# A change to a kernel

A Trainium2 kernel in raw Bass. Each change is traced through the code before it is run; then its result is given, and at the end why.

## The inputs

From the reference program:

~~~python
kernel_name = 'mk_conv_attn_hybrid_d2_conv_nchw128_r2_04ec46'
~~~

The reference program's inputs, by name, type and shape:

~~~text
x: float32 [8, 64, 32, 32]
L0_conv_offset_w: float32 [18, 64, 3, 3]
L0_conv_offset_b: float32 [18]
L0_conv_weight: float32 [64, 64, 3, 3]
L0_conv_bias: float32 [64]
L1_attn_w_q: float32 [1024, 64]
L1_attn_w_k: float32 [1024, 64]
L1_attn_w_v: float32 [1024, 64]
L1_attn_w_o: float32 [64, 1024]
L1_ffn_sigma: float32 [16]
L1_ffn_phi: float32 [2048, 16]
L1_ffn_M_u: float32 [4, 3, 64, 64]
L1_ffn_M_phi_plus: float32 [4, 16, 64, 64]
L1_ffn_M_phi_minus: float32 [4, 16, 64, 64]
L1_ffn_log_weights: float32 [4]
L1_ffn_gumbel: float32 [4]
~~~

## The kernel

This version passes the check below. Parts that the changes do not touch are left out, as marked.

~~~python
from contextlib import ExitStack
import numpy as np
import concourse.bass as bass
from concourse import mybir
F32 = mybir.dt.float32
BF16 = mybir.dt.bfloat16
F32R = mybir.dt.float32r
I32 = mybir.dt.int32
ALU = mybir.AluOpType
ACT = mybir.ActivationFunctionType
AX = mybir.AxisListType
P = 128
B, C, H, W = 8, 64, 32, 32
S = H * W
G = B // 2
NT = S // P
# ... lines 17 to 21 left out
HEADS, E = 16, 64
# ... lines 23 to 31 left out
    def __init__(self, eng, sem, base=0):
        self.eng, self.sem, self.base, self.n = eng, sem, base, 0
# ... lines 34 to 37 left out
def wait_apart(eng, sem, value, apart):
    eng.wait_ge(sem, value)
    eng.sem_inc(apart, 1)
def open_memory(nc, ctx, stage):
    def sb(name, shape, dt=F32):
        return ctx.enter_context(nc.sbuf_tensor(f"{stage}_{name}", shape, dt))
    def ps(name, shape, dt=F32):
        return ctx.enter_context(nc.psum_tensor(f"{stage}_{name}", shape, dt))
    def sem(name):
        return ctx.enter_context(nc.semaphore(f"{stage}_{name}"))
    return sb, ps, sem
def offsets_stage(nc, m, d):
    with ExitStack() as ctx:
        sb, ps, sem = open_memory(nc, ctx, "offsets")
# ... lines 52 to 64 left out
        offS = sb("offS", [36, S])
# ... lines 66 to 81 left out
        s_dve = sem("dve")
        s_apart = sem("apart")
# ... lines 84 to 108 left out
        with nc.Block() as block:
            @block.sync
            def _(sp):
# ... lines 112 to 119 left out
                sp.dma_start(m.ident[:, :], d.ident).then_inc(s_const, 16)
# ... lines 121 to 144 left out
            def _(dve):
                do = Chain(dve, s_dve)
# ... lines 147 to 158 left out
                do(dve.tensor_tensor(dev[:, :], mv[:, :, 0], mean[:, :], ALU.subtract))
                do(dve.tensor_tensor(dev[:, :], dev[:, :], dev[:, :], ALU.mult))
                do(dve.tensor_tensor(var[:, :], mv[:, :, 1], dev[:, :], ALU.add))
                dve.sem_inc(s_sq, 1)
                dve.wait_ge(s_avg, 2)
                do(dve.tensor_scalar(var[:, :], psA[:, G:2 * G], GN_EPS, None, ALU.add))
# ... lines 165 to 169 left out
                with dve.Fori(0, G) as g:
                    step = Chain(dve, s_dve, g * N + do.n)
                    dve.wait_ge(s_pixps, 3 * g + 3)
                    dve.tensor_scalar(xpad[:, 1:H + 1, 1:W + 1], m.X[:, g, :].rearrange("p (h w) -> p h w", h=H),
                                      mean[:, bass.ds(g, 1)], rstd[:, bass.ds(g, 1)], ALU.subtract,
                                      ALU.mult).then_inc(s_xpad, 1)
                    dve.wait_ge(s_offT, g + 1)
                    step(dve.tensor_tensor(at[:, :, :, :, :].rearrange("p t b k y -> p (t b k y)"),
                                           psT[:, 0:NT * 36],
                                           base[:, :, :, :].rearrange("p t b o -> p (t b o)"), ALU.add))
# ... lines 180 to 186 left out
                    step(dve.tensor_tensor(f_, f_, ab_, ALU.subtract))
                    step(dve.tensor_scalar(f_, f_, float(H - 1), None, ALU.min))
                    step(dve.tensor_tensor(far_, a_, f_, ALU.subtract))
                    step(dve.tensor_scalar(near_, far_, -1.0, 1.0, ALU.mult, ALU.add))
# ... lines 191 to 197 left out
                    step(dve.scalar_tensor_tensor(
                        out=idxf[:, g, :, :, :].rearrange("p t b k -> p (t b k)"),
                        in0=fl[:, :, :, :, 0].rearrange("p t b k -> p (t b k)"), scalar=float(HP),
                        in1=fl[:, :, :, :, 1].rearrange("p t b k -> p (t b k)"), op0=ALU.mult, op1=ALU.add))
                    assert step.n == N
                do = Chain(dve, s_dve, G * N + do.n)
                flat = idxf[:, :, :, :, :].rearrange("p g t b k -> p (g t b k)")
                do(dve.tensor_tensor(flat, flat, rowbase[:, :], ALU.add))
                do(dve.tensor_copy(m.IDX[:, :, :, :].rearrange("p n b k -> p (n b k)"), flat))
            @block.tensor
            def _(pe):
# ... lines 209 to 214 left out
                with pe.Fori(0, G) as g:
# ... lines 216 to 224 left out
                    for n in range(NCH):
# ... lines 226 to 228 left out
                        ins = pe.transpose(psP[0:w, n // 4, (n % 4) * P:(n % 4) * P + P], flat[:, n * P:n * P + w],
                                           m.ident[:, :])
# ... lines 231 to 234 left out
                    wait_apart(pe, s_offread, g + 1, s_apart)
                    for t in range(NT):
                        ins = pe.transpose(psT[:, 36 * t:36 * t + 36], offS[:, P * t:P * t + P], m.ident[0:36, 0:36])
                    ins.then_inc(s_offT, 1)
            @block.scalar
            def _(act):
# ... lines 241 to 243 left out
                with act.Fori(0, G) as g:
# ... lines 245 to 248 left out
                    for k, w, n in ((0, 4, P), (1, 4, P), (2, 1, P), (2, 1, PIX - (NCH - 1) * P)):
# ... lines 250 to 254 left out
                        ins = act.activation(pixT[0:n, first:first + w, :].rearrange("p a b -> p (a b)"),
                                             psP[0:n, k, (first % 4) * P:(first % 4 + w) * P], ACT.Copy)
                        if k < 2 or n < P:
                            ins.then_inc(s_pixT, 1)
def deform_stage(nc, m, d):
    with ExitStack() as ctx:
        sb, ps, sem = open_memory(nc, ctx, "deform")
# ... lines 262 to 299 left out
        s_dve = sem("dve")
        s_apart = sem("apart")
# ... lines 302 to 323 left out
        with nc.Block() as block:
# ... lines 325 to 347 left out
            def _(pool):
                with pool.Fori(0, G * NT) as it:
                    for r in range(2):
                        wait_apart(pool, s_gfree[r], it + 1, s_apart)
                        pool.tensor_copy(idx[:, r, :], m.IDX[:, it, r, :]).then_inc(s_idx, 1)
                        wait_apart(pool, s_idx, 2 * it + r + 1, s_apart)
# ... lines 354 to 359 left out
            def _(dve):
# ... lines 361 to 363 left out
                dve.tensor_tensor(ws[:, 1, :, :], wf[:, :, :], ws[:, 0, :, :].bitcast(F32), ALU.subtract).then_inc(s_wh, 1)
                N = 8
                with dve.Fori(0, G) as g:
                    with dve.Fori(0, NT) as t:
                        for r in range(2):
                            it = g * NT + t
                            step = Chain(dve, s_dve, it * N + 2 * r)
# ... lines 371 to 374 left out
                            step(dve.tensor_tensor(half[:, :, :, :].rearrange("p k q c -> p k (q c)"),
                                                   gat[:, r, :, 0:2, :].rearrange("p k q c -> p k (q c)"),
                                                   gat[:, r, :, 2:4, :].rearrange("p k q c -> p k (q c)"), ALU.add))
                            dve.sem_inc(s_gfree[r], 1)
                            dve.wait_ge(s_smpT, 2 * it + r + 1)
                            dve.tensor_tensor(smp[:, r, :].rearrange("p (k c) -> p k c", k=K2), half[:, :, 0, :],
                                              half[:, :, 1, :], ALU.add).then_inc(s_smp, 1)
                        it = g * NT + t
                        step = Chain(dve, s_dve, it * N + 4)
# ... lines 384 to 387 left out
                        dve.sem_inc(s_apart, 1)
# ... lines 389 to 391 left out
                        step(dve.tensor_scalar(var[:, :], mv[:, :, 1], LN_EPS, None, ALU.add))
# ... lines 393 to 395 left out
                        for r in range(2):
                            ins = dve.tensor_scalar(xn[:, r, :], m.T[:, 2 * g + (r + 1), t, :], mv[:, r, 0:1], rstd[:, r:r + 1],
                                                    ALU.subtract, ALU.mult)
# ... lines 399 to 403 left out
                        dve.tensor_tensor(xt[:, :, C + 1:P], xn[:, :, 1:C], xt[:, :, 1:C].bitcast(F32),
                                          ALU.subtract).then_inc(s_xtl, 1)
                        dve.wait_ge(s_xh, it + 1)
                        dve.tensor_tensor(xT[C:P, :, :], psX[0:C, :, :], xT[0:C, :, :].bitcast(F32),
                                          ALU.subtract).then_inc(s_xT, 1)
            @block.tensor
            def _(pe):
                pe.wait_ge(s_w, 48)
                with pe.Fori(0, G * NT) as it:
                    for r in range(2):
# ... lines 414 to 416 left out
                        for k in range(5):
                            w = P if k < 4 else C
                            ins = pe.transpose(psT[0:w, r, k // 4, (k % 4) * P:(k % 4) * P + P],
                                               smp[:, r, k * P:k * P + w], m.ident[:, :])
# ... lines 421 to 427 left out
                        pe.matmul(psR[:, r, 0:C], xs[:, :], m.ident[:, C * r:C * r + C], start=False,
                                  stop=True).then_inc(s_res, 1)
                    wait_apart(pe, s_xn, it + 1, s_apart)
                    for r in range(2):
                        ins = pe.transpose(psX[0:C, r, :], xn[:, r, :], m.ident[:, :])
                    ins.then_inc(s_xnT, 1)
            @block.scalar
            def _(act):
                with act.Fori(0, G) as g:
                    with act.Fori(0, NT) as t:
                        it = g * NT + t
                        act.wait_ge(s_res, 2 * it + 2)
                        act.activation(xs[:, :], m.X[:, g, bass.ds(t * P, P)], ACT.Copy).then_inc(s_xs, 1)
                        for r in range(2):
# ... lines 442 to 444 left out
                            act.activation(smpT[:, r, 0:4, :].rearrange("p k n -> p (k n)"), psT[:, r, 0, :], ACT.Copy)
                            act.activation(smpT[0:C, r, 4, :], psT[0:C, r, 1, 0:P], ACT.Copy).then_inc(s_evac, 1)
                        for r in range(2):
                            n = it * 2 + r
                            act.wait_ge(s_res, n + 3)
                            act.activation(m.T[:, g * 2 + (r + 1), t, :], psR[:, r, 0:C], ACT.Copy).then_inc(s_out, 1)
                        act.wait_ge(s_var, it + 1)
                        act.activation(std[:, :], var[:, :], ACT.Sqrt).then_inc(s_std, 1)
# ... lines 453 to 464 stand in the diff
def half_steps(half):
# ... lines 466 to 481 stand in the diff
def reads_before(units, n, by_act):
    return sum((u[0] in BY_ACT) == by_act for _, _, u in units[:n])
ACT_AHEAD, DVE_AHEAD = reads_before(AHEAD, N_AHEAD, True), reads_before(AHEAD, N_AHEAD, False)
ACT_BODY, DVE_BODY = reads_before(ORDER, N_BODY, True), reads_before(ORDER, N_BODY, False)
def columns(step):
    tiles = STEPS[step]
    if len(tiles) == 1:
        width = S - P * tiles[0]
        lead = HB - width // 2 if width > HB else 0
        return lead, [(tiles[0], P * tiles[0], lead, lead + width)]
    if tiles[0] > tiles[1]:
        return P, [(tiles[0], S - 2 * P, 0, 2 * P), (tiles[1], P * tiles[1], 2 * P, 2 * P + S - P * tiles[1])]
    first = S - P * tiles[0]
    return 0, [(tiles[0], P * tiles[0], 0, first), (tiles[1], P * tiles[1], first, first + S - P * tiles[1])]
def by_bank(first, end):
# ... lines 497 to 502 stand in the diff
    NIT = B * HEADS // BODY_HEADS
    CB = HEADS // BODY_HEADS
    poff, pstep, ptot = {}, [], 0
    for tiles in STEPS:
        if tiles[0] % 4 == 3:
            ptot += P
        pstep.append(ptot)
        for j in tiles:
            poff[j] = ptot
            ptot += S - P * j
    with ExitStack() as ctx:
        sb, ps, sem = open_memory(nc, ctx, "attention")
        xb = sb("xb", [P, 2, S], F32R)
# ... lines 516 to 518 left out
        cosT = sb("cosT", [P, S])
        sinT = sb("sinT", [P, S])
        KA = sb("KA", [P, 4, S], F32R)
        QA = sb("QA", [P, 4, S], F32R)
        KB = sb("KB", [P, 4, S], F32R)
        QB = sb("QB", [P, 4, S], F32R)
        tA = sb("tA", [P, 2, HB])
        tB = sb("tB", [P, 2, HB])
        qk = sb("qk", [P, 2, HB])
        nat_h = sb("nat_h", [P, 4, HB], F32R)
        nat_l = sb("nat_l", [P, 4, HB], F32R)
        probs = sb("probs", [P, 2, S])
        probs_h = sb("probs_h", [P, ptot], F32R)
        probs_l = sb("probs_l", [P, ptot], F32R)
# ... lines 533 to 539 stand in the diff
        mask_b = sb("mask_b", [P, 2, P], BF16)
        wvd = yT[0:C, :, :].rearrange("p a (h n) -> p (a h) n", n=P)
        wv = tA[0:C, :, :].rearrange("p a (h n) -> p (a h) n", n=C)
        wod = tB[0:C, :, :].rearrange("p a (h n) -> p (a h) n", n=C)
        pss = ps("pss", [P, SLOTS, S])
        psY = ps("psY", [P, S])
        s_const = sem("const")
# ... lines 547 to 549 left out
        s_apart = sem("apart")
        s_in = [sem("in0"), sem("in1")]
        s_full = sem("full")
        s_act = sem("act")
        s_dve = sem("dve")
# ... lines 555 to 557 left out
        s_xt = [sem("xt0"), sem("xt1")]
        s_pv = sem("pv")
        s_lo = sem("lo")
        s_sum = sem("sum")
        s_H = sem("H")
        s_dup = sem("dup")
        s_low = sem("low")
# ... lines 565 to 571 stand in the diff
            def _(sp):
                sp.dma_start(wv[:, :, :], d.wv).then_inc(s_wv, 16)
                sp.dma_start(wod[:, :, :], d.wo).then_inc(s_wv, 16)
                sp.dma_start(cosT[:, :], d.cos).then_inc(s_const, 16)
                sp.dma_start(sinT[:, :], d.sin).then_inc(s_const, 16)
                sp.dma_start(mask_f[:, :, :], d.masks).then_inc(s_const, 16)
                sp.wait_ge(s_wv, 32)
                sp.wait_ge(s_const, 48)
            @block.tensor
            def _(pe):
                pe.wait_ge(s_diff, 3)
                for h in range(HEADS):
                    ins = pe.matmul(pss[:, 0, C * h:C * h + C], wvd[:, h, :], wod[:, h, :], start=True, stop=True)
                ins.then_inc(s_wvo, 1)
            @block.scalar
            def _(act):
                act.wait_ge(s_init, 2)
                act.wait_ge(s_wvo, 1)
                act.activation(wo[:, :, 0:E], pss[:, 0, :].rearrange("p (h e) -> p h e", h=HEADS), ACT.Copy).then_inc(s_wvo, 1)
# ... lines 591 to 601 left out
            def _(dve):
# ... lines 603 to 605 left out
                for n in range(2):
                    dve.tensor_tensor(wvd[:, :, C * n + 1:C * n + C], wv[:, :, 1:C],
                                      wv[:, :, 0:1].to_broadcast([C, HEADS, C - 1]), ALU.subtract).then_inc(s_diff, 1)
                for t in (QB, KB):
# ... lines 610 to 614 left out
                dve.tensor_copy(identb[:, :], m.ident[:, :]).then_inc(s_zero, 1)
                dve.wait_ge(s_const, 48)
                dve.tensor_copy(mask_b[:, :, :], mask_f[:, :, :]).then_inc(s_zero, 1)
                dve.sem_inc(s_lo, 2 + NS)
                dve.sem_inc(s_sum, 2)
                dve.sem_inc(s_H, 2)
                dve.sem_inc(s_T, 2)
        with nc.Block() as block:
            @block.sync
            def _(sp):
                def load(r, image, pair):
                    sp.dma_start(xb[:, r, :].bitcast(F32), d.xn[image]).then_inc(s_in[r], 16)
                    sp.dma_start(wt[:, r, :, :, :].rearrange("p s a n -> p (s a n)").bitcast(F32),
                                 d.wsplit[pair].rearrange("p s n -> p (s n)")).then_inc(s_in[r], 16)
                def copy(pp, r, done):
                    w, c = divmod(r, 2)
                    cols = slice(c * HB, (c + 1) * HB)
                    sp.wait_ge(s_H, done + r + 3)
                    for n in range(2):
                        rows, others = slice(E * n, E * n + E), slice(E * (1 - n), E * (1 - n) + E)
                        for dst in ((KA[rows, 2 * pp + n, cols], KB[rows, 2 * pp + n, cols]),
                                    (QA[rows, 2 * pp + n, cols], QA[others, 2 * pp + n, cols]))[w]:
                            sp.dma_start(dst.bitcast(F32), nat_h[rows, r, :].bitcast(F32)).then_inc(s_dup, 16)
                    sp.wait_ge(s_low, done + r + 1)
                    for n in range(2):
                        rows, others = slice(E * n, E * n + E), slice(E * (1 - n), E * (1 - n) + E)
                        if w == 0:
                            sp.dma_start(KA[others, 2 * pp + n, cols].bitcast(F32),
                                         nat_l[rows, r, :].bitcast(F32)).then_inc(s_dup, 16)
                        else:
                            sp.dma_start(QB[rows, 2 * pp + n, cols].bitcast(F32),
                                         nat_l[rows, r, :].bitcast(F32)).then_inc(s_ql, 16)
                def tokens(half, image):
                    tiles = slice(4 * half, 4 * half + 4)
                    sp.dma_start(xt[:, tiles, :].bitcast(F32), d.xt[image, :, tiles, :]).then_inc(s_xt[half], 16)
                load(0, 0, 0)
                for half in range(2):
                    tokens(half, 0)
                load(1, 0, 1)
                for r in range(4):
                    copy(0, r, 0)
# ... lines 656 to 665 stand in the diff
                            cc = c + (2 - pp)
                            load(pp, (b + cc // CB) % B, (cc % CB) * 2 + pp)
                    for half in range(2):
                        sp.wait_ge(s_pv, BODY_HEADS * NS * CB * b + (BODY_HEADS * NS * CB + HALF_STEPS[half][1] + 1))
                        tokens(half, (b + 1) % B)
                sp.wait_ge(s_in[0], 32 * NIT + 64)
                sp.wait_ge(s_in[1], 32 * NIT + 32)
                sp.wait_ge(s_dup, KQ_COPIES * (2 * NIT + 1))
                sp.wait_ge(s_ql, 64 * (2 * NIT + 1))
                for half in range(2):
                    sp.wait_ge(s_xt[half], 16 * B + 16)
            @block.tensor
            def _(pe):
                def unit(h, u, slot, it, head=None):
# ... lines 680 to 686 stand in the diff
                            pe.wait_ge(s_dup, KQ_COPIES * (2 * it + h // 2) + KQ_COPIES)
                            pe.wait_ge(s_ql, 64 * (2 * it + h // 2) + 64)
                            pe.wait_ge(s_act, it * ACT_BODY + (ACT_AHEAD + ROW_READ[h]))
                        for kt_, q0, c0, c1 in columns(j)[1]:
                            for a, (kt, qt) in enumerate(((KA, QA), (KB, QB))):
                                for p0, p1 in by_bank(c0, c1):
                                    pe.matmul(out[:, p0:p1], kt[:, h, P * kt_:P * kt_ + P],
                                              qt[:, h, q0 + p0 - c0:q0 + p1 - c0], start=(a == 0), stop=(a == 1))
                            d0 = c0 + P * kt_ - q0
                            ins = pe.matmul(out[:, d0:d0 + P], identb[:, :], mask_b[:, 1, :], start=False, stop=True,
                                            skip_group_check=True)
                    elif kind == "max":
                        if u == FIRST_MAX[h % 2]:
                            pe.wait_ge(s_dup, KQ_COPIES * (2 * it + (h + 1) // 2) + KQ_COPIES)
                        first = 0
                        for i in u[1:]:
                            width = (i + 1) * P
                            for p0, p1 in by_bank(first, first + width):
                                p1 = max(p1, p0 + 2 * P)
                                pe.matmul(out[:, p0:p1], QA[:, nh, i * P:(i + 1) * P], KA[:, nh, p0 - first:p1 - first],
                                          start=True, stop=True)
                            first += width
# ... lines 709 to 722 stand in the diff
                                                xb[:, pp, c * HB:(c + 1) * HB], start=(part == 0), stop=(part == 1))
                    elif kind == "out":
                        project(out, (h - 1) % 2, BODY_HEADS * it + h + 1, head)
                        return
                    ins.then_inc(s_full, 1)
                def project(out, buffer, count, head):
                    pe.wait_ge(s_y, count)
                    for t in range(NT):
                        ins = pe.matmul(out[:, t * P:t * P + E + 1], yT[:, buffer, t * P:(t + 1) * P], wo[:, head, :],
                                        start=True, stop=True)
                    ins.then_inc(s_full, 1)
                keys = [kt_ for tiles in STEPS for kt_ in tiles]
                last_key = [kt_ for kt_ in keys if kt_ < 4][-1], keys[-1]
                def pv(it, h, j, b=None):
                    pe.wait_ge(s_lo, BODY_HEADS * NS * it + NS * h + j + 3 + NS)
                    if j == 0 and (h >= 0):
                        pe.wait_ge(s_y, BODY_HEADS * it + h + 1)
# ... lines 740 to 742 left out
                    for kt_ in STEPS[j]:
                        q = poff[kt_] - P * kt_
                        for a, (cols, pr) in enumerate(((P, probs_h), (C, probs_l))):
                            for c0, c1 in by_bank(P * kt_, S):
# ... lines 747 to 752 left out
                def pv_due(it, n, place, b):
                    h, j, _ = ORDER[n]
                    if (j, place) in PV_AT:
                        step = PV_AT[j, place]
                        pv(it, h - (step < 0), step % NS, b)
                for n, (h, _, u) in enumerate(AHEAD):
                    if n >= SLOTS:
# ... lines 760 to 766 stand in the diff
                            pv(0, -1, j)
                with pe.Fori(0, B) as b:
                    with pe.Fori(0, CB) as c:
                        it = b * CB + c
                        for n, (h, j, u) in enumerate(ORDER):
                            pv_due(it, n, "before" if u[0] == "S" else None, b)
                            if n >= SLOTS:
                                by_act = ORDER[n - SLOTS][2][0] in BY_ACT
                                count = reads_before(ORDER, n - SLOTS, by_act) + 1
                                pe.wait_ge(s_act if by_act else s_dve,
                                           it * (ACT_BODY if by_act else DVE_BODY) + ((ACT_AHEAD if by_act else DVE_AHEAD) + count))
                            elif n == 0:
                                pe.wait_ge(s_act, it * ACT_BODY + ACT_AHEAD)
                                pe.wait_ge(s_dve, it * DVE_BODY + DVE_AHEAD)
                            unit(h, u, (N_AHEAD + n) % SLOTS, it, (BODY_HEADS * c + HEADS - 1) % HEADS if h == 0 else BODY_HEADS * c + (h - 1))
                            pv_due(it, n, "after" if u[0] == "S" else None, b)
                            pv_due(it, n, "end" if n + 1 == N_BODY or ORDER[n + 1][2][0] == "S" else None, b)
                for j in range(NS - PV_LAG, NS):
                    pv(NIT, -1, j)
                pe.wait_ge(s_act, NIT * ACT_BODY + ACT_AHEAD)
                pe.wait_ge(s_dve, NIT * DVE_BODY + DVE_AHEAD)
                project(pss[:, 0, :], 1, BODY_HEADS * NIT + 1, HEADS - 1)
            @block.scalar
            def _(act):
                def leave(it, h):
                    act.wait_ge(s_pv, BODY_HEADS * NS * it + NS * h + 2 * NS)
                    act.activation(yT[:, h % 2, :], psY[:, :], ACT.Copy).then_inc(s_y, 1)
                def unit(h, u, slot, n, it):
                    nh = (h + 1) % BODY_HEADS
                    if u[0] == "S":
                        j = u[1]
                        width = widths(j)
                        lead, _ = columns(j)
                        act.wait_ge(s_full, n + 1)
                        act.wait_ge(s_lo, BODY_HEADS * NS * it + NS * h + j + 1 + NS)
                        act.activation(probs[:, j % 2, 0:width], pss[:, slot, lead:lead + width], ACT.Exp,
                                       scale=float(E) ** -0.5)
                        act.wait_ge(s_pv, BODY_HEADS * NS * it + NS * h + j + 1)
                        act.activation(probs_h[:, pstep[j]:pstep[j] + width], pss[:, slot, lead:lead + width], ACT.Exp,
                                       scale=float(E) ** -0.5).then_inc(s_act, 1)
# ... lines 807 to 828 stand in the diff
                def scale_out(slot, buffer, before):
                    out = pss[:, slot, :].rearrange("p (t c) -> p t c", t=NT)
                    dve.reciprocal(rec[:, :], out[:, :, E]).then_inc(s_rec, 1)
                    wait_apart(dve, s_T, before + 1, s_apart)
                    dve.wait_ge(s_rec, before + 1)
                    dve.tensor_tensor(scaled[:, buffer, :, :], out[:, :, 0:E],
                                      rec[:, :].unsqueeze(2).to_broadcast([P, NT, E]), ALU.mult).then_inc(s_dve, 1)
                def unit(h, u, slot, n, R, before=None):
                    nh = (h + 1) % BODY_HEADS
                    if u[0] not in BY_ACT:
                        dve.wait_ge(s_full, n + 1)
                    if u[0] == "max":
                        first = 0
                        for i in u[1:]:
                            ins = dve.tensor_reduce(mx[:, nh % 2, i:i + 1], pss[:, slot, first:first + (i + 1) * P], AX.X,
                                                    ALU.max)
                            first += (i + 1) * P
                        ins.then_inc(s_dve, 1)
                    if u[0] == "rope":
                        r = u[1]
                        cols = slice((r % 2) * HB, (r % 2 + 1) * HB)
                        dve.wait_ge(s_sum, R + r + 1)
                        dve.tensor_tensor(tA[:, r % 2, :], pss[:, slot, 0:HB], cosT[:, cols], ALU.mult)
                        dve.tensor_tensor(tB[:, r % 2, :], pss[:, slot, HB:2 * HB], sinT[:, cols],
# ... lines 853 to 877 stand in the diff
                                cols = slice(pstep[j], pstep[j] + widths(j))
                                dve.tensor_tensor(probs_l[:, cols], probs[:, j % 2, 0:widths(j)],
                                                  probs_h[:, cols].bitcast(F32), ALU.subtract).then_inc(s_lo, 1)
                dve.wait_ge(s_full, N_AHEAD + N_BODY * NIT + 1)
# ... lines 882 to 920 stand in the diff
    return reads_before(ORDER, n + 1, by_act) - ((ACT_BODY if by_act else DVE_BODY) if h < 0 else 0)
ROW_READ = [after(h - 1, "row", True) for h in range(BODY_HEADS)]
MAX_READ = [after(h, "max", False) for h in range(BODY_HEADS)]
SEGMENTS = [(0, 64, 3), (64, 128, 2), (128, 256, 1), (256, 512, 0)]
LN_AT = 8
PHI = HB + 2 * P
def spectral_stage(nc, m, d):
    with ExitStack() as ctx:
        sb, ps, sem = open_memory(nc, ctx, "spectral")
        mix = sb("mix", [P, KF, NSC, 2, 2, C], F32R)
        mixu = sb("mixu", [P, 2, NSC, 3, P])
        sig = sb("sig", [P, KF])
# ... lines 933 to 949 left out
        s_dve = sem("dve")
        s_apart = sem("apart")
        s_sq = sem("sq")
        s_ex = sem("ex")
        def norm(dve, g, count):
# ... lines 955 to 959 left out
            dve.sem_inc(s_apart, 1)
# ... lines 961 to 964 left out
            step(dve.tensor_scalar(var[:, :, :], mv[:, :, :, 1], LN_EPS, None, ALU.add))
# ... lines 966 to 968 left out
            for t in range(NT):
                for b in range(2):
                    ins = dve.tensor_scalar(un[:, t, b, :], m.T[:, 2 * g + (1 + b), t, :], mv[:, t, b, 0:1],
                                            rstd[:, t, b:b + 1], ALU.subtract, ALU.mult)
# ... lines 973 to 976 left out
        with ExitStack() as pre:
# ... lines 978 to 995 left out
            with nc.Block() as block:
# ... lines 997 to 1014 left out
                def _(pool):
# ... lines 1016 to 1018 left out
                    for n in range(2 * NSC):
# ... lines 1020 to 1022 left out
                        pool.tensor_tensor(part[:, odd], mp[:, i], mm[:, i], ALU.subtract if odd else ALU.add).then_inc(s_part, 1)
                @block.scalar
                def _(act):
# ... lines 1026 to 1032 left out
                    for n in range(2 * NSC):
                        i, odd = divmod(n, 2)
                        act.wait_ge(s_cum, n + 1)
                        act.activation(mix[:, :, i, odd, 0, :], cum[:, odd], ACT.Copy).then_inc(s_mh, 1)
                @block.vector
                def _(dve):
                    do = Chain(dve, s_dve)
# ... lines 1040 to 1042 left out
                    dve.tensor_tensor(phis[:, 1, :], phif[:, :], phis[:, 0, :].bitcast(F32), ALU.subtract).then_inc(s_phi, 1)
                    norm(dve, 0, 0)
                    dve.wait_ge(s_small, 48)
                    do(dve.tensor_tensor(lw[:, :], lw[:, :], gum[:, :], ALU.add))
                    do(dve.tensor_reduce(top[:, 0:1], lw[:, :], AX.X, ALU.max))
                    do(dve.tensor_scalar(lw[:, :], lw[:, :], top[:, 0:1], None, ALU.subtract))
                    dve.sem_inc(s_ex, 1)
                    dve.wait_ge(s_sq, 3)
                    do(dve.tensor_reduce(top[:, 0:1], soft[:, :], AX.X, ALU.add))
# ... lines 1052 to 1056 left out
                    for i in range(NSC):
                        do(dve.tensor_tensor(hard[:, i:i + 1], eq[:, i:i + 1], open_[:, :], ALU.mult))
                        do(dve.tensor_tensor(open_[:, :], open_[:, :], hard[:, i:i + 1], ALU.subtract))
                    do(dve.tensor_tensor(w[:, :], hard[:, :], soft[:, :], ALU.subtract))
                    do(dve.tensor_tensor(w[:, :], w[:, :], soft[:, :], ALU.add))
                    dve.wait_ge(s_zero, 1)
                    dve.wait_ge(s_w, 16 * 6)
                    def lower(n):
                        i, odd = divmod(n, 2)
                        dve.wait_ge(s_mh, n + 1)
                        do(dve.tensor_tensor(mix[:, :, i, odd, 1, :], cum[:, odd], mix[:, :, i, odd, 0, :].bitcast(F32),
                                             ALU.subtract))
                    for n in range(2 * NSC):
                        i, odd = divmod(n, 2)
                        dve.wait_ge(s_part, n + 1)
                        if i:
                            dve.scalar_tensor_tensor(out=cum[:, odd], in0=part[:, odd], scalar=w[:, i:i + 1],
                                                     in1=cum[:, odd], op0=ALU.mult, op1=ALU.add).then_inc(s_cum, 1)
                        else:
                            dve.tensor_scalar(cum[:, odd], part[:, odd], w[:, 0:1], None, ALU.mult).then_inc(s_cum, 1)
                        if odd:
                            if i:
                                do(dve.scalar_tensor_tensor(out=cumu[:, :, :], in0=mu[:, i], scalar=w[:, i:i + 1],
                                                            in1=cumu[:, :, :], op0=ALU.mult, op1=ALU.add))
# ... lines 1081 to 1086 left out
                        if n:
                            lower(n - 1)
                    lower(2 * NSC - 1)
        perm = sb("perm", [P, 2, 2, P])
        traw = sb("traw", [P, NT, 2, C])
        uT = sb("uT", [P, 2 + S])
# ... lines 1093 to 1110 left out
        s_low = sem("low")
# ... lines 1112 to 1130 left out
        with nc.Block() as block:
# ... lines 1132 to 1154 left out
            def _(pe):
                with pe.Fori(0, G) as g:
                    def conv(k):
                        pe.wait_ge(s_tz[k % 2], 64 * KF // 2 * g + 64 * (k // 2) + 64)
                        for e in range(4):
# ... lines 1160 to 1163 left out
                            for n, (x, y) in enumerate(((0, 0), (0, 1), (1, 0))):
# ... lines 1165 to 1171 left out
                    def mix_in(k):
                        pe.wait_ge(s_lo, 64 * g + 4 * k + 8)
                        for odd in range(2):
                            for c, (lo, hi, scales) in enumerate(SEGMENTS):
# ... lines 1176 to 1183 left out
                    for t in range(NT):
                        ins = pe.transpose(psE[:, t // 4, (t % 4) * P:(t % 4) * P + P],
                                           un[:, t].rearrange("p b c -> p (b c)"), m.ident[:, :])
# ... lines 1187 to 1195 left out
                    for c, (lo, hi, scales) in enumerate(SEGMENTS):
# ... lines 1197 to 1205 left out
                    for c, (lo, hi, scales) in enumerate(SEGMENTS):
                        for p in range(2):
                            for b in range(2):
                                for t in range(lo // C, hi // C):
                                    pe.matmul(segment(c, slice(0, C))[:, 2 * p + b, C * t - lo:C * t - lo + C],
                                              traw[:, t, b, :], m.ident[:, p:P:2], start=False, stop=False,
# ... lines 1212 to 1220 left out
            def _(act):
                with act.Fori(0, G) as g:
                    act.wait_ge(s_uTps, g + 1)
                    act.activation(uT[:, 2:2 + S], psE[:, 0:2, :].rearrange("p a n -> p (a n)"), ACT.Copy).then_inc(s_uT, 1)
                    act.wait_ge(s_upps, g + 1)
                    act.activation(up[:, 0, :, :, :].rearrange("p a b n -> p (a b n)"),
                                   psE[:, 2:4, :].rearrange("p a n -> p (a n)"), ACT.Copy).then_inc(s_up, 1)
                    for k in range(KF):
                        act.wait_ge(s_mix, KF * g + k + 1)
                        for e in range(4):
                            act.wait_ge(s_full, 64 * g + 4 * k + e + 9)
                            for b in range(2):
                                rows = slice(C * b, C * b + C)
                                ins = act.activation(eo[rows, k % 2, e // 2, e % 2, b, :], psE[rows, e, :], ACT.Copy,
                                                     scale=sig[rows, k:k + 1])
# ... lines 1236 to 1239 left out
                    act.activation(low[:, :], acc[C:P, :], ACT.Copy).then_inc(s_low, 1)
            @block.vector
            def _(dve):
                with dve.Fori(0, G) as g:
                    dve.wait_ge(s_up, g + 1)
                    dve.tensor_tensor(up[:, 1, :, :, :].rearrange("p a b n -> p (a b n)"),
                                      psE[:, 2:4, :].rearrange("p a n -> p (a n)"),
                                      up[:, 0, :, :, :].rearrange("p a b n -> p (a b n)").bitcast(F32),
                                      ALU.subtract).then_inc(s_upl, 1)
                    for k in range(KF):
                        for e in range(4):
                            dve.wait_ge(s_hi, 64 * g + 4 * k + e + 1)
                            for b in range(2):
                                rows, other = slice(C * b, C * b + C), slice(C * (1 - b), C * (1 - b) + C)
                                ins = dve.scalar_tensor_tensor(
                                    out=eo[other, k % 2, e // 2, e % 2, b, :], in0=psE[rows, e, :], scalar=sig[rows, k:k + 1],
                                    in1=eo[rows, k % 2, e // 2, e % 2, b, :].bitcast(F32), op0=ALU.mult, op1=ALU.subtract)
# ... lines 1257 to 1259 left out
                    dve.wait_ge(s_low, g + 1)
                    dve.wait_ge(s_out, 16 * g + 16)
                    for c, (lo, hi, _) in enumerate(SEGMENTS):
                        ins = dve.tensor_tensor(
                            fin[:, :, lo:hi, :].rearrange("c b n a -> c a b n"),
                            segment(c, slice(0, C)).rearrange("p (a b) n -> p a b n", a=2),
                            low[:, 4 * lo:4 * hi].rearrange("p (a b n) -> p a b n", a=2, b=2), ALU.add)
                    ins.then_inc(s_fin, 1)
def program(nc, a, out):
# ... lines 1269 to 1275 left out
    d.rowbase, d.ident, d.cos, d.sin = a["rowbase"], a["ident"], a["cos"], a["sin"]
    d.perm, d.masks = a["perm"], a["masks"]
    d.table = nc.dram_tensor("table", (FRONT + B * PIX, 4, C), F32).ap()
    d.xn = nc.dram_tensor("xn", (B, P, S), F32).ap()
# ... lines 1280 to 1283 left out
    with ExitStack() as ctx:
        sb, ps, sem = open_memory(nc, ctx, "kept")
        m.ident = sb("ident", [P, P])
        m.T = sb("T", [P, B + 1, NT, C])
        with ExitStack() as conv:
            sbc, _, _ = open_memory(nc, conv, "conv")
            m.X = sbc("X", [P, G, S])
# ... lines 1291 to 1296 left out
def constants():
# ... lines 1298 to 1307 left out
    theta = (np.arange(S, dtype=f)[:, None] * angle[None, :]).astype(np.float64)
# ... lines 1309 to 1319 left out
    return dict(
        pair_avg=np.where(p[:, None] // 2 == p[None, :] // 2, 0.5, 0).astype(f),
        base=base.reshape(P, NT, 2, 18), rowbase=np.repeat(rowbase, P, 0), ident=np.eye(P, dtype=f),
        cos=np.ascontiguousarray(cos[feat // 2]), sin=np.ascontiguousarray(sign * sin[feat // 2]), perm=perm, masks=masks)
def layouts(i):
# ... lines 1325 to 1330 left out
    phi = i["L1_ffn_phi"][:S].reshape(HB, 2, KF).transpose(2, 1, 0)
# ... lines 1332 to 1355 left out
~~~

## The check

Each version is built for the chip and then run in the instruction-level simulator with its race detector on. The run must end, and the outputs must be finite and agree with the reference within bounds. A version can fail by a data race, a semaphore race, a deadlock, NaN or inf, wrong values, a read of memory that it has not written, or a refusal by the build. The simulator fills memory that was never written with NaN and refuses most reads of bytes that still belong to an earlier tile.

## Change 1, to the kernel above

~~~diff
--- before.py
+++ after.py
@@ -453,12 +453,21 @@
                         act.wait_ge(s_xnT, it + 1)
                         act.wait_ge(s_st, 16 * it + 16)
                         act.activation(xT[0:C, :, :], psX[0:C, :, :], ACT.Copy).then_inc(s_xh, 1)
-STEPS = [(0,), (7, 6), (1,), (3,), (2,), (4, 5)]
+STEPS = [(0,), (3,), (7, 6), (4, 5), (1,), (2,)]
 NS = len(STEPS)
 UNITS = {
-    0: [[("max", 0, 6), ("rope", 0), ("max", 5, 1), ("rope", 1)], [("rope", 2)], [("max", 3, 2)], [("rope", 3), ("max", 4)],
-        [("max", 7)], [("out",), ("row",)]],
-    1: [[("max", 4, 2)], [("max", 3, 1), ("max", 7)], [], [("max", 5, 0)], [("max", 6)], [("out",), ("row",)]],
+    0: [[("max", 4, 2)],
+        [("rope", 2)],
+        [("max", 7), ("rope", 3)],
+        [("max", 0, 5)],
+        [("max", 1, 3), ("max", 6)],
+        [("out",), ("row",)]],
+    1: [[("rope", 0)],
+        [],
+        [("max", 0, 6), ("max", 5, 1)],
+        [("max", 3)],
+        [("max", 7), ("max", 4, 2)],
+        [("out",), ("row",), ("rope", 1)]],
 }
 LAST_MAX = [[u for units in UNITS[h] for u in units if u[0] == "max"][-1] for h in range(2)]
 FIRST_MAX = [[u for units in UNITS[h] for u in units if u[0] == "max"][0] for h in range(2)]
@@ -466,16 +475,20 @@
     steps = [j for j, tiles in enumerate(STEPS) if any(t // 4 == half for t in tiles)]
     return steps[0], steps[-1]
 HALF_STEPS = [half_steps(half) for half in range(2)]
+POOL_ORDER = [("add", 0, 0), ("add", 1, 0), ("lower", 0, 0), ("add", 2, 0), ("lower", 1, 0), ("lower", 2, 0), ("add", 3, 0), ("lower", 3, 0), ("token", 0, 0), ("token", 1, 0)]
 BODY_HEADS = 4
-UPPER_AT = {0: 0, 2: 1, 3: 2, 4: 3}
+UPPER_AT = {(0, 1): [0], (0, 2): [1], (0, 3): [2], (0, 4): [3]}
 SLOTS = 3
 PV_LAG = 2
 KQ_COPIES = 16 * (2 * 6 + 2 * 4)
-PV_AT = {(0, "before"): -2, (1, "after"): -1, (2, "end"): 0, (4, "before"): 1, (4, "after"): 2, (5, "end"): 3}
-LEAVE_AT = 1
+PV_AT = {(1, "after"): -2, (1, "end"): -1, (3, "after"): 0, (4, "after"): 1, (5, "before"): 2, (5, "end"): 3}
+LEAVE_AT = 2
+def target(h):
+    return (h + 2 + h % 2) // 2
+EARLY = [u[1] for units in UNITS[1] for u in units if u[0] == "rope"]
 ORDER = [(h, j, u) for h in range(BODY_HEADS) for j in range(NS) for u in [("S", j)] + UNITS[h % 2][j]]
 AHEAD = [(2, NS - 1, ("rope", r)) for r in range(4)] + \
-        [(3, NS - 1, u) for units in UNITS[1] for u in units if u[0] in ("max", "row")]
+        [(3, NS - 1, u) for units in UNITS[1] for u in units if u[0] in ("max", "row", "rope")]
 N_BODY, N_AHEAD = len(ORDER), len(AHEAD)
 assert N_BODY % SLOTS == 0
 BY_ACT = ("S", "row")
@@ -497,6 +510,8 @@
     return [(max(first, c), min(end, c + HB)) for c in range(0, S, HB) if max(first, c) < min(end, c + HB)]
 def widths(step):
     return sum(S - P * j for j in STEPS[step])
+def place(head, unit):
+    return [(h, u) for h, _, u in ORDER].index((head, unit))
 def places(kind):
     return [i for i, (_, _, u) in enumerate(ORDER) if u[0] == kind]
 def attention_stage(nc, m, d):
@@ -533,7 +548,6 @@
         yT = sb("yT", [P, 2, S])
         scaled = sb("scaled", [P, 2, NT, C])
         mx = sb("mx", [P, 2, NT])
-        mx_b = sb("mx_b", [P, 2, NT, 2], BF16)
         rec = sb("rec", [P, NT])
         identb = sb("identb", [P, P], BF16)
         mask_f = sb("mask_f", [P, 2, P])
@@ -565,7 +579,6 @@
         s_ql = sem("ql")
         s_rec = sem("rec")
         s_T = sem("T")
-        s_mx = sem("mx")
         s_y = sem("y")
         with nc.Block() as block:
             @block.sync
@@ -656,10 +669,12 @@
                 sp.wait_ge(s_full, 4)
                 load(0, 0, 2)
                 rope1, rope0 = [i for i, (_, _, u) in enumerate(ORDER) if u == ("rope", 3)]
+                free1, free0 = [reads_before(ORDER, [o[0] for o in ORDER].index(h), True) for h in (0, 2)]
                 with sp.Fori(0, B) as b:
                     with sp.Fori(0, CB) as c:
                         it = b * CB + c
-                        for pp, last_rope in ((1, rope1), (0, rope0)):
+                        for pp, last_rope, free in ((1, rope1, free1), (0, rope0, free0)):
+                            wait_apart(sp, s_act, it * ACT_BODY + (ACT_AHEAD + free), s_apart)
                             for r in range(4):
                                 copy(pp, r, 8 * it + 4 * (2 - pp))
                             sp.wait_ge(s_full, it * N_BODY + (N_AHEAD + last_rope + 1))
@@ -680,7 +695,7 @@
                     kind = u[0]
                     out = pss[:, slot, :]
                     nh = (h + 1) % BODY_HEADS
-                    pp = 1 - h // 2
+                    pp = target(h) % 2
                     if kind == "S":
                         j = u[1]
                         if j == 0:
@@ -709,14 +724,13 @@
                             ins = pe.matmul(out[:, first - P:first], identb[:, :], mask_b[:, 0, :],
                                             start=False, stop=True, skip_group_check=True)
                     elif kind == "row":
-                        pe.wait_ge(s_mx, 2 * BODY_HEADS * it + 2 * h + 4)
+                        pe.wait_ge(s_dve, it * DVE_BODY + (DVE_AHEAD + MAX_READ[h]))
                         for i in range(NT):
-                            ins = pe.matmul(out[0:2, i * P:(i + 1) * P], mx_b[:, nh % 2, i, :], identb[:, :],
-                                            start=True, stop=True)
+                            ins = pe.transpose(out[0:1, i * P:(i + 1) * P], mx[:, nh % 2, i:i + 1], m.ident[:, :])
                     elif kind == "rope":
                         w, c = divmod(u[1], 2)
                         if u[1] == 0:
-                            pe.wait_ge(s_in[pp], 32 * (it + 1 + h // 2))
+                            pe.wait_ge(s_in[pp], 32 * (it + target(h) // 2 + 1))
                         for a in range(2):
                             for part in range(2):
                                 ins = pe.matmul(out[:, a * HB:(a + 1) * HB], wt[:, pp, part, 2 * (1 - w) + a, :],
@@ -760,7 +774,7 @@
                         by_act = AHEAD[n - SLOTS][2][0] in BY_ACT
                         pe.wait_ge(s_act if by_act else s_dve, reads_before(AHEAD, n - SLOTS, by_act) + 1)
                     unit(h, u, n % SLOTS, -1)
-                    if u == ("rope", 3):
+                    if n == 3:
                         pe.wait_ge(s_xt[0], 16)
                         pe.wait_ge(s_xt[1], 16)
                         for j in range(NS - PV_LAG):
@@ -807,22 +821,28 @@
                     if u[0] == "row":
                         row = 0 if nh % 2 else E
                         act.wait_ge(s_full, n + 1)
-                        act.activation(QB[row:row + 2, nh, :], pss[0:2, slot, :], ACT.Copy, scale=-1.0).then_inc(s_act, 1)
-                def upper(r, R):
-                    act.wait_ge(s_sum, R + r + 3)
+                        act.activation(QB[row:row + 1, nh, :], pss[0:1, slot, :], ACT.Copy, scale=-1.0).then_inc(s_act, 1)
+                def upper(r, pair):
+                    if not isinstance(pair, int) or pair:
+                        wait_apart(act, s_dup, KQ_COPIES * pair, s_apart)
+                    act.wait_ge(s_sum, 4 * pair + r + 3)
                     act.activation(nat_h[:, r, :], qk[:, r % 2, :], ACT.Copy).then_inc(s_H, 1)
                 for n, (h, _, u) in enumerate(AHEAD):
                     if n in (4, 5):
                         for r in (2 * (n - 4), 2 * (n - 4) + 1):
                             upper(r, 0)
                     unit(h, u, n % SLOTS, n, -1)
+                for j in range(NS):
+                    for r in UPPER_AT.get((1, j), []):
+                        upper(r, 1)
                 with act.Fori(0, NIT) as it:
                     for n, (h, j, u) in enumerate(ORDER):
                         unit(h, u, (N_AHEAD + n) % SLOTS, it * N_BODY + (N_AHEAD + n), it)
                         if u[0] == "S" and j == LEAVE_AT:
                             leave(it, h - 1)
-                        if (n + 1 == N_BODY or ORDER[n + 1][2][0] == "S") and h % 2 == 0 and j in UPPER_AT:
-                            upper(UPPER_AT[j], 8 * it + (4 if h == 0 else 8))
+                        if n + 1 == N_BODY or ORDER[n + 1][2][0] == "S":
+                            for r in UPPER_AT.get((h % 2, j), []):
+                                upper(r, 2 * it + target(h))
                 leave(NIT, -1)
             @block.vector
             def _(dve):
@@ -853,25 +873,14 @@
                                           ALU.mult).then_inc(s_dve, 1)
                     if u[0] == "out":
                         scale_out(slot, h % 2, before)
-                def split_maxima(h, seen, before):
-                    nh = (h + 1) % BODY_HEADS
-                    dve.wait_ge(s_dve, seen)
-                    dve.tensor_copy(mx_b[:, nh % 2, :, 0], mx[:, nh % 2, :]).then_inc(s_mx, 1)
-                    dve.wait_ge(s_mx, before + 1)
-                    dve.tensor_tensor(mx_b[:, nh % 2, :, 1], mx[:, nh % 2, :], mx_b[:, nh % 2, :, 0],
-                                      ALU.subtract).then_inc(s_mx, 1)
                 for n, (h, _, u) in enumerate(AHEAD):
-                    unit(h, u, n % SLOTS, n, 0)
-                    if u == LAST_MAX[1]:
-                        split_maxima(h, DVE_AHEAD, 0)
+                    unit(h, u, n % SLOTS, n, 0 if n < 4 else 4)
                 with dve.Fori(0, B) as b:
                     with dve.Fori(0, CB) as c:
                         it = b * CB + c
                         for n, (h, j, u) in enumerate(ORDER):
-                            unit(h, u, (N_AHEAD + n) % SLOTS, it * N_BODY + (N_AHEAD + n), 8 * it + (4 if h < 2 else 8),
+                            unit(h, u, (N_AHEAD + n) % SLOTS, it * N_BODY + (N_AHEAD + n), 8 * it + 4 * target(h),
                                  BODY_HEADS * it + h)
-                            if u == LAST_MAX[h % 2]:
-                                split_maxima(h, it * DVE_BODY + (DVE_AHEAD + MAX_READ[h]), 2 * BODY_HEADS * it + 2 * h + 2)
                             if n + 1 == N_BODY or ORDER[n + 1][2][0] == "S":
                                 at = reads_before(ORDER, ORDER.index((h, j, ("S", j))), True) + 1
                                 dve.wait_ge(s_act, it * ACT_BODY + (ACT_AHEAD + at))
@@ -882,39 +891,52 @@
                 scale_out(0, 0, BODY_HEADS * NIT)
             @block.gpsimd
             def _(pool):
-                def add(r, read, R):
+                def add(r, read, pair):
+                    if not isinstance(pair, int) or 4 * pair + r > 1:
+                        wait_apart(pool, s_low, 4 * pair + (r - 1), s_apart)
                     pool.wait_ge(s_dve, read)
                     pool.tensor_tensor(qk[:, r % 2, :], tA[:, r % 2, :], tB[:, r % 2, :], ALU.add).then_inc(s_sum, 1)
-                def lower(r, R):
-                    pool.wait_ge(s_H, R + r + 3)
-                    pool.wait_ge(s_sum, R + min(r + 2, 4) + 2)
+                def lower(r, pair):
+                    if not isinstance(pair, int) or pair:
+                        wait_apart(pool, s_ql if r > 1 else s_dup, (64 if r > 1 else KQ_COPIES) * pair, s_apart)
+                    wait_apart(pool, s_sum, 4 * pair + r + 3, s_apart)
+                    pool.wait_ge(s_H, 4 * pair + r + 3)
                     pool.tensor_tensor(nat_l[:, r, :], qk[:, r % 2, :], nat_h[:, r, :].bitcast(F32),
                                        ALU.subtract).then_inc(s_low, 1)
-                    pool.wait_ge(s_low, R + r + 1)
-                def pair(reads, R):
-                    add(0, reads[0], R)
-                    add(1, reads[1], R)
-                    for r in range(4):
-                        lower(r, R)
-                        if r < 2:
-                            add(r + 2, reads[r + 2], R)
                 def add_out(read, buffer, image, before):
                     wait_apart(pool, s_T, before + 2, s_apart)
                     wait_apart(pool, s_dve, read, s_apart)
                     t = m.T[:, image, :, :].rearrange("p t c -> p (t c)")
                     pool.tensor_tensor(t, t, scaled[:, buffer, :, :].rearrange("p t c -> p (t c)"),
                                        ALU.add).then_inc(s_T, 1)
-                pair(range(1, 5), 0)
-                ropes, outs = places("rope"), places("out")
+                outs = places("out")
+                for kind, r, _ in [o for o in POOL_ORDER if o[2]] + [o for o in POOL_ORDER if not o[2]]:
+                    if kind == "add":
+                        add(r, r + 1, 0)
+                    elif kind == "lower":
+                        lower(r, 0)
+                for kind, r, later in POOL_ORDER:
+                    if later and kind == "add":
+                        add(r, DVE_AHEAD, 1)
+                    elif later:
+                        lower(r, 1)
                 with pool.Fori(0, B) as b:
                     with pool.Fori(0, CB) as c:
                         it = b * CB + c
                         for k in range(2):
-                            reads = [it * DVE_BODY + (DVE_AHEAD + reads_before(ORDER, n, False) + 1) for n in ropes[4 * k:4 * k + 4]]
-                            pair(reads, 8 * it + (4 if k == 0 else 8))
-                            for h in (2 * k, 2 * k + 1):
-                                add_out(it * DVE_BODY + (DVE_AHEAD + reads_before(ORDER, outs[h], False) + 1), h % 2,
-                                        b + (c + CB - 1) // CB if h == 0 else b + 1, BODY_HEADS * it + h)
+                            for kind, r, later in POOL_ORDER:
+                                pair = 2 * it + (k + 1 + later)
+                                if kind == "add":
+                                    early = r in EARLY
+                                    h = 2 * k + (2 * later - 1 if early else 0)
+                                    seen = reads_before(ORDER, place(h, ("rope", r)), False) + 1 if h >= 0 else 0
+                                    add(r, it * DVE_BODY + (DVE_AHEAD + seen), pair)
+                                elif kind == "lower":
+                                    lower(r, pair)
+                                else:
+                                    h = 2 * k + r
+                                    add_out(it * DVE_BODY + (DVE_AHEAD + reads_before(ORDER, outs[h], False) + 1), h % 2,
+                                            b + (c + CB - 1) // CB if h == 0 else b + 1, BODY_HEADS * it + h)
                 add_out(NIT * DVE_BODY + (DVE_AHEAD + 1), 0, B, BODY_HEADS * NIT)
 def after(h, kind, by_act, back=0):
     n = [i for i, (hh, _, u) in enumerate(ORDER) if hh == h % BODY_HEADS and u[0] == kind][-1]
~~~

### Trace

1. The diff, in order.
- STEPS, UNITS: new tile and unit order. Head 1/3 now carries ropes 0 and 1, with `("rope", 1)` after out and row.
- POOL_ORDER, UPPER_AT, PV_AT, LEAVE_AT, target, EARLY: new placement. AHEAD gains head 3's two ropes.
- place(): a lookup.
- `mx_b` and `s_mx` removed.
- SP: new `s_act` wait before the copies into KA, QA, KB, QB.
- PE: `pp` by target. Row unit uses fp32 transposes of `mx` after a wait on `s_dve`. Rope waits on `s_in` renumbered. `n == 3` replaces a test.
- ACT: row copies one partition. upper() waits on `s_dup`.
- DVE: split_maxima removed, R renumbered.
- Pool: add and lower with waits on `s_low`, `s_sum`, `s_dup`, `s_ql`, and early ropes.

2. Counts. A head-0 body has 6 S + 9 units = 15, and head 1 has 6 + 9 = 15. N_BODY = 60, divisible by 3. AHEAD is ropes 0-3 (n=0..3), rope0 (4), max 0,6 (5), max 5,1 (6), max 3 (7), max 7 (8), max 4,2 (9), row (10), rope1 (11). N_AHEAD = 12, ACT_AHEAD = 1, DVE_AHEAD = 11. DVE units per head are 8, so DVE_BODY = 32. Both heads' maxima name tiles 0 to 7 once, and no unit is wider than 1024 columns. The ring of slots is consistent.

3. Do the ropes reach the right pair? target is 1, 2, 2, 3. Pair 2it+1 takes ropes 0,1 from the previous head 3 and 2,3 from head 0. Pair 2it+2 takes them from heads 1 and 2. Rope 0 at h=1, it=0 waits `s_in[0]` ≥ 64, met by `load(0, 0, 2)`. At h=3 it waits `s_in[1]` ≥ 64, met by the load after head 0's rope 3. In AHEAD h=3, it=-1 gives 32. All agree.

4. Can tA, qk or nat buffers be overwritten early? The DVE rope waits `s_sum` ≥ 4·pair+r+1. With two initial counts, that is add number 4·pair+r-2 finished, the last reader of that tA half. add waits `s_low` ≥ 4·pair+r-1, so lower two places back is done, and that lower had waited for its upper through `s_H`. upper waits 320·pair on `s_dup`; a pair gives 20 increments of 16 = 320. lower r>1 waits 64·pair on `s_ql`, which counts the QB copies of `nat_l[:, 2:4]`. Closed, for pair 1, a middle pair and pair 64.

5. Does SP copy over K or Q still in use? For pp=1, free1 = 0, so the wait is it·ACT_BODY + 1: every row and S of the previous iteration has been read, so the matmuls on heads 2 and 3 ended. For pp=0, free0 covers heads 0 and 1. The maxima of those heads precede their rows. Closed.

6. Is there a cycle through pv? Step 5 of head h-1 is issued at (1,"end"). leave runs on ACT after S2 and waits 24it+6h+6. `pv(h,0)` at (3,"after") waits `s_y` ≥ 4it+h+1, which that leave supplies. Steps 0-3 of a head are issued by its end, so the next head's S0-S3 find `s_pv` met; S4 and S5 need pv issued at j=1. The Pool's lower0 waits upper0 at j=1, and add3 needs lower1, whose upper1 comes at j=2, ahead of upper3 at j=4. No cycle appears. Lines 740 to 742, with the token wait, are left out.

7. Row unit in the body. The old chain was split_maxima, waiting `s_dve` for all maxima, then `s_mx`. The new line is `pe.wait_ge(s_dve, it * DVE_BODY + (DVE_AHEAD + MAX_READ[h]))`. MAX_READ[h] counts DVE units through the head's last max. For h=0 that is max42, rope2, max7, rope3, max05, max13, max6 = 7, leaving out after it. Through head 3 it is 32 minus out and rope1 = 30. For it=0, h=3 the value is 0+11+30 = 41, exactly the increment of the last reduce. Closed in the body.

8. Row unit in AHEAD. `unit(h, u, n % SLOTS, -1)` calls it with it=-1, h=3, so the wait is -32 + 11 + 30 = 9. Does the ninth DVE increment include the last max? AHEAD's DVE order is: ropes 1-4, rope0 5, max 0,6 6, max 5,1 7, max 3 8, max 7 9, max 4,2 10, rope1 11. The last max is number 10. The mismatch comes from `out`: in ORDER both out and rope1 follow the last max, but AHEAD filters out `out`, so subtracting from the end removes two where only one follows.

9. Could another wait cover it? The row is n=10; the slot wait is on n-3 = 7 (max 3), giving `s_dve` ≥ 8. The PE's own order before it only shows that the max 4,2 matmuls were issued. No `s_mx` remains. The PE then executes `pe.transpose(out[0:1, ...], mx[:, nh % 2, i:i + 1], m.ident[:, :])` for i=0..7 with nh=0, reading mx columns 4 and 2 of buffer 0. The writers are the two `tensor_reduce` instructions of max 4,2, whose increment is the tenth. Nothing orders those writes before the PE's reads.

10. How near are they in time? At `s_dve` = 9 the Vector engine has just finished max 7 and starts reduces over 640 and 384 columns. The Trainium skill's Vector page gives tensor_reduce the 1× rate only, so these take roughly a microsecond, while the third transpose follows within a short time. The read very likely comes first. Columns 4 and 2 of that buffer have no earlier writer in the printed lines, so NaN could also be read.

11. The legality of the transpose, fp32 [128,1] against fp32 ident into PSUM partition 0, raises no rule. The one-row ACT copy reads what it writes.

12. Weighing: steps 3 to 7 close. Step 8 is an ordering hole in the prologue, present on every schedule since no path reaches the tenth increment. The unordered SBUF read and write of `mx` should be reported by the race detector; NaN is the secondary form. The forecast is a data race.

Verdict before the run: it fails with a data race (chance of passing: 4 in 100).

### Result

The version failed with a data race.

~~~text
RaceCondition: Single-core race (core 0)
WRITE(attention_mx) without proper synchronization with prior op READ(attention_mx) which is PE instruction #991, but this WRITE is only synchronized with PE instructions through #986.
Prior Instruction I-1336 :  PE Matmult out=[dt.float32@attention_pss_set+1536:[[3072, 1], [1, 128]]] in=[dt.float32@kept_ident_set:[[128, 128], [1, 128]], dt.float32@attention_mx_set+4:[[16, 128], [1, 1]]] start_tensor_calc=True stop_tensor_calc=True is_transpose=True tile_size=(128, 32) tile_position=(0, 0) 
Current Instruction I-2523 : DVE TensorReduce wait:S[attention_full]>=10 out=[dt.float32@attention_mx_set+4:[[16, 128], [1, 1]]] in=[dt.float32@attention_pss_set:[[3072, 128], [1, 640]]] op=AluOpType.max axis=AxisListType.X 
~~~

## Trying a fix

Steps 8 and 9 found this fault. The write waiting `attention_full` >= 10 is the prologue's ("max", 4, 2), column 4; PE #991 is the row transpose of that column, and the order known ends at #986. A repair must make that row wait for the tenth `s_dve` increment, counted in AHEAD; the body's waits stay.

~~~diff
--- before.py
+++ after.py
@@ -725,5 +725,9 @@
                                             start=False, stop=True, skip_group_check=True)
                     elif kind == "row":
-                        pe.wait_ge(s_dve, it * DVE_BODY + (DVE_AHEAD + MAX_READ[h]))
+                        if head is None:
+                            last = AHEAD.index((h, NS - 1, LAST_MAX[h % 2]))
+                            pe.wait_ge(s_dve, reads_before(AHEAD, last + 1, False))
+                        else:
+                            pe.wait_ge(s_dve, it * DVE_BODY + (DVE_AHEAD + MAX_READ[h]))
                         for i in range(NT):
                             ins = pe.transpose(out[0:1, i * P:(i + 1) * P], mx[:, nh % 2, i:i + 1], m.ident[:, :])
~~~

In AHEAD the last max has index 9, all ten units up to it are read by Vector, so the wait becomes 10 and covers both reduces of max 4,2. The tenth increment needs only work already issued ahead of the row, so no cycle arises. The body passes a head and keeps its correct counts. The remaining risk is a second fault hidden so far, in the Pool, copy or token waits; the counts recomputed for pairs 0, 1 and later agree. Chance of passing: 84 in 100.

The patched version passed the check.

The run confirms that the race on `mx` is gone and that no second fault shows; the patched version was not run on a chip. The patch cures the fault: the row of AHEAD now waits for its last reduce, and the loop body keeps its counts. It gives up no part of the change and needs no order beyond that last maximum, which the one wait covers for all eight transposes. The printed lines show no other place with this slip.

## Why change 1 failed

The rule comes from the code and the message: the row's read of `mx` must be ordered after the last reduce that writes what it reads, here by a wait that covers that reduce's increment.

Before the change, `split_maxima(h, DVE_AHEAD, 0)` waited for every Vector unit of AHEAD (9 then), and the row waited for `s_mx` to reach -8 + 6 + 4 = 2.

A chip would be harmed too: the Trainium skill's architecture page says engines run in parallel and synchronize only through semaphores, so the row sent to QB can hold stale values.

The trace in hindsight. Steps 8 and 9 decided it and hold: the wait of 9 against the tenth increment, with the slot wait at 8. Recounted: N_AHEAD 12, DVE_AHEAD 11, DVE_BODY 32, MAX_READ[3] 30, and 20 copies times 16 = 320 for `s_dup`. Step 10's timing is an estimate that no run measured. The message settles race against unwritten read as the first failure. The patched version keeps the rest of the change, so the doubts on the buffers, copies and `s_pv` chain in steps 3 to 6, the token wait of the left-out lines included, close for the simulator.

To carry over. When a change replaces a handshake by a count shared between a prologue and a loop body, and reorders or filters the units, recount the prologue's own increments up to the last writer; subtracting a body length from a body count holds only if the same number of counted units follows that writer in both.
